# A change to a kernel

A Trainium2 kernel in raw Bass. Each change is traced through the code before it is run; then its result is given, and at the end why.

## The inputs

From the reference program:

~~~python
kernel_name = 'mk_vit_tower_cls_d2_tok_img768_r4_66144b'
~~~

The reference program's inputs, by name, type and shape:

~~~text
x: float32 [32, 3, 64, 64]
cls_tok: float32 [1, 1, 192]
L0_tok_W: float32 [192, 768]
L0_tok_b: float32 [192]
L0_attn_w_qkv: float32 [192, 576]
L0_attn_b_qkv: float32 [576]
L0_attn_w_l: float32 [12, 12]
L0_attn_b_l: float32 [12]
L0_attn_w_w: float32 [12, 12]
L0_attn_b_w: float32 [12]
L0_attn_w_proj: float32 [192, 192]
L0_attn_b_proj: float32 [192]
L0_ffn_norm_scale: float32 [192]
L0_ffn_gate_w: float32 [16, 192]
L0_ffn_gate_b: float32 [16]
L0_ffn_mlp1_w: float32 [16, 768, 192]
L0_ffn_mlp1_b: float32 [16, 768]
L0_ffn_mlp2_w: float32 [16, 192, 384]
L0_ffn_mlp2_b: float32 [16, 192]
L1_attn_Wb: float32 [192, 192]
L1_attn_bb: float32 [192]
L1_attn_Wd: float32 [192, 1]
L1_attn_bd: float32 [1]
L1_attn_Wi: float32 [192, 192]
L1_attn_bi: float32 [192]
L1_attn_gamma: float32 [192]
L1_attn_beta: float32 [192]
L1_ffn_router_w: float32 [192, 8]
L1_ffn_wi: float32 [8, 192, 768]
L1_ffn_wo: float32 [8, 768, 192]
~~~

## The kernel

This version passes the check below. Parts that the changes do not touch are left out, as marked.

~~~python
import math
from contextlib import ExitStack
import concourse.bass as bass
from concourse import mybir
F32 = mybir.dt.float32
F32R = mybir.dt.float32r
BF16 = mybir.dt.bfloat16
I32 = mybir.dt.int32
ALU = mybir.AluOpType
ACT = mybir.ActivationFunctionType
AX_X = mybir.AxisListType.X
IMAGES, PATCHES, DIM = 32, 16, 192
SEQ = PATCHES + 1
TOKENS = IMAGES * SEQ
IMG_TILE = 7
TILE = IMG_TILE * SEQ
NTILES = -(-IMAGES // IMG_TILE)
TILE_IMGS = [min(IMG_TILE, IMAGES - IMG_TILE * i) for i in range(NTILES)]
ROWS = [n * SEQ for n in TILE_IMGS]
HALF = TOKENS // 2
PAD_A = IMAGES // 2 - 2 * IMG_TILE
PAD_B = IMG_TILE - PAD_A
KA, KB = 128, DIM - 128
PIX = 768
PIXC = PIX // 128
HEADS, HDIM = 12, 16
HG = HEADS // 2
HROWS = HG * SEQ
HD = HG * HDIM
E0, F0, TOPK = 16, 384, 4
E1, F1 = 8, 768
# ... lines 32 to 37 left out
NBLK = DIM // 3
# ... lines 39 to 44 left out
def layout(blocks):
    at, out = 0, {}
# ... lines 47 to 53 left out
PK2, PK2_COLS = layout([
    ("scale", DIM), ("gb", E0), ("b1", E0 * 6), ("ball", 7), ("gamma", DIM), ("beta", DIM), ("sel", NBLK),
    ("wall_a", 7 * NBLK), ("gate_a", E0), ("rout_a", E1), ("wall_b", 7 * NBLK), ("gate_b", E0), ("rout_b", E1)])
SPLIT2 = 2 * (7 * NBLK + E0 + E1)
RW, RW_COLS = layout([
    ("ones", 128), ("bv", DIM), ("bw", HEADS * SEQ), ("b2", DIM)])
def build(nc, xp, tokw, rows, pk1, pk2, w0, w1, out):
    ctx = ExitStack()
    with ctx:
        def sb(name, shape, dt=F32, stack=ctx):
            return stack.enter_context(nc.sbuf_tensor(name, shape, dt))
        def sem(name):
            return ctx.enter_context(nc.semaphore(name))
        pk2_sb = sb("pk2_sb", [128, PK2_COLS])
        rows_sb = sb("rows_sb", [16, RW_COLS + KB])
        ident = sb("ident", [128, 128])
# ... lines 70 to 72 left out
        xt = sb("xt", [128, 2, TOKENS])
# ... lines 74 to 81 left out
        gl = sb("gl", [128, NTILES, E0])
# ... lines 83 to 90 left out
        count = sb("count", [128, NTILES])
        comb = sb("comb", [128, NTILES, E0])
# ... lines 93 to 98 stand in the diff
        at_col = sb("at_col", [128, 1])
        later = sb("later", [128, 128], BF16)
# ... lines 101 to 108 left out
        over = sb("over", [1, 4, E1])
        offs = sb("offs", [1, E1 + 2], I32)
        b1x = sb("b1x", [128, E0 * 6])
# ... lines 112 to 119 stand in the diff
        w1_lo = [sb(f"w1_lo{k}", [128, 2 * W1C], F32R) for k in range(2)]
        early = ExitStack()
        pk1_sb = sb("pk1_sb", [128, PK1_COLS], stack=early)
        xp_sb = sb("xp_sb", [128, PIXC * TOKENS], stack=early)
        tokw_sb = sb("tokw_sb", [128, PIXC + 1, DIM], stack=early)
        q_sb = sb("q_sb", [128, 2, TOKENS], stack=early)
        bv_rows = sb("bv_rows", [128, DIM], stack=early)
        wq_hi = sb("wq_hi", [128, 2, 3 * DIM], F32R, stack=early)
        wq_lo = sb("wq_lo", [128, 2, 3 * DIM], F32R, stack=early)
        k_sb = sb("k_sb", [128, 2, TOKENS], stack=early)
        v_pad = sb("v_pad", [128, NTILES, HEADS, 32], stack=early)
# ... lines 131 to 134 left out
        ssum = sb("ssum", [128, 4, IMAGES // 2], stack=early)
        srec = sb("srec", [128, 4, IMAGES // 2], stack=early)
# ... lines 137 to 142 stand in the diff
        bvec = sb("bvec", [128, 3, HALF], stack=scan)
        bsq = sb("bsq", [128, 3, HALF], stack=scan)
# ... lines 145 to 184 left out
        ps = ctx.enter_context(nc.psum_tensor("ps", [128, 8, 512], F32))
# ... lines 186 to 188 left out
        def p2(name, r=128):
            a, n = PK2[name]
            return pk2_sb[0:r, a:a + n]
        def p2_parts(name):
            (a, n), (b, _) = PK2[name + "_a"], PK2[name + "_b"]
            o = PK2["wall_a"][0]
            return [t[:, c - o:c - o + n] for t in (p2_hi, p2_lo) for c in (a, b)]
# ... lines 196 to 198 left out
        def tile_cols(i):
            return slice(TILE * i, TILE * i + ROWS[i])
        tokw_in, rows_in, pk1_in, pk2_in, ident_in = (sem(n) for n in ("tokw_in", "rows_in", "pk1_in", "pk2_in", "ident_in"))
        xp_in = [sem(f"xp_in{i}") for i in range(NTILES)]
        cleared = sem("cleared")
        tok_mm, dve_step = sem("tok_mm"), sem("dve_step")
        ln = [dict(mean=sem(f"ln{k}_mean"), sd=sem(f"ln{k}_sd"), xn=sem(f"ln{k}_xn")) for k in range(5)]
        tr = [dict(mm=sem(f"tr{k}_mm"), act=sem(f"tr{k}_act"), dve=sem(f"tr{k}_dve")) for k in range(5)]
        qk_mm, q_ready, k_ready, v_mm, v_ready = (sem(n) for n in ("qk_mm", "q_ready", "k_ready", "v_mm", "v_ready"))
        qd_ready, sc_mm, sco_ready, mixes_ready, lg_mm, lg_ready = (sem(n) for n in (
            "qd_ready", "sc_mm", "sco_ready", "mixes_ready", "lg_mm", "lg_ready"))
        lg_shift, exp_ready, prob_ready = (sem(n) for n in ("lg_shift", "exp_ready", "prob_ready"))
        mix_mm, abd_ready, abd_act, proj_mm = (
# ... lines 212 to 217 stand in the diff
        ct_mm, ct_ready, acc_ready, ot_mm = (sem(n) for n in ("ct_mm", "ct_ready", "acc_ready", "ot_mm"))
        comb_out, bc_mm, acc_tail = sem("comb_out"), sem("bc_mm"), sem("acc_tail")
        comb_in = [sem(f"comb_in{k}") for k in range(3)]
        moe = [dict(raw1=[sem(f"m{k}_raw1_{j}") for j in range(2)], raw2=[sem(f"m{k}_raw2_{j}") for j in range(2)],
                    **{n: sem(f"m{k}_{n}") for n in names})
               for k, names in enumerate((
                   ("w1_hi", "w1_lo", "w2_hi", "w2_lo", "up", "gact", "lin", "scaled", "clamp", "aval", "hid_hi", "hid_lo", "down"),
                   ("w1_hi", "w1_lo", "w2_hi", "w2_lo", "up", "hid_hi", "hid_lo", "down", "y_act", "y_dve")))]
        wall_mm, bvec_ready, dec_ready, inj_ready = (sem(n) for n in ("wall_mm", "bvec_ready", "dec_ready", "inj_ready"))
        nsq_ready, norm_ready, ang_ready, sin_ready = (
            sem(n) for n in ("nsq_ready", "norm_ready", "ang_ready", "sin_ready"))
        scan_step = [sem(f"scan_step{k}") for k in range(2)]
# ... lines 230 to 233 left out
        offs_ready, row_ready, rows_out, hs_in, o_ready, pool_step = (
            sem(n) for n in ("offs_ready", "row_ready", "rows_out", "hs_in", "o_ready", "pool_step"))
        shift4, habs_ready = sem("shift4"), sem("habs_ready")
        stored = sem("stored")
        SORT_BANKS = ((0, 1, 2), (3, 4, 5))
# ... lines 239 to 241 left out
        FINAL_BANKS = (0, 1, 2, 6, 3)
        ACC_BANKS = (0, 1, 2, 3)
# ... lines 244 to 249 stand in the diff
        ATTEND_BANKS = (0, 1, 2, 3, 4)
        PROJ_BANKS = (5, 6, 7, 0, 1)
        TURN_BANKS = {0: (0, 1, 2, 3, 4), 2: (2, 3, 4, 5, 6), 3: (1, 2, 3, 4, 5), 4: (5, 6, 7, 0, 1)}
# ... lines 253 to 258 stand in the diff
            dict(E=E1, C=C1, W2=W2C1, dram=w1, s=moe[1]),
        ]
# ... lines 261 to 267 left out
            period(n_experts - 1, 1, n_experts // 2 - 1, 2, True, False)
            period(n_experts, 0, n_experts // 2, 2, False, False)
# ... lines 270 to 277 stand in the diff
            for half in (slice(0, KB), slice(KB, 128)):
                sp.dma_start(pk1_sb[half, QKV_TAIL], pk1[0:KB, QKV_TAIL]).then_inc(qkv_in, 16)
            sp.dma_start(pk1_sb[:, QKV_AT.stop:PK1_COLS], pk1[:, QKV_AT.stop:PK1_COLS]).then_inc(pk1_in, 16)
            sp.dma_start(bv_rows[:], rows[0:1, RW["bv"][0]:RW["bv"][0] + DIM].partition_broadcast(128)).then_inc(bv_in, 16)
            sp.dma_start(rows_sb[:, 0:RW_COLS], rows).then_inc(rows_in, 16)
            sp.dma_start(wmix[HROWS:HROWS + 1, 0].rearrange("p g n -> p (g n)"),
                         rows[0:1, RW["bw"][0]:RW["bw"][0] + HEADS * SEQ]).then_inc(rows_in, 16)
            sp.dma_start(pk2_sb[:, 0:SPLIT2_TAIL.start], pk2[:, 0:SPLIT2_TAIL.start]).then_inc(pk2_in, 16)
            for half in (slice(0, KB), slice(KB, 128)):
                sp.dma_start(pk2_sb[half, SPLIT2_TAIL], pk2[0:KB, SPLIT2_TAIL]).then_inc(pk2_in, 16)
# ... lines 288 to 314 left out
            for b in range(2, BLOCKS):
                e, k = b, b % 2
                if b == E1:
                    sp.wait_ge(offs_ready, 3)
                    e = sp.value_load(offs[0:1, E1 + 1:E1 + 2], min_val=0, max_val=E1 - 1)
                sp.wait_ge(s["w1_hi"], 2 * b - 2)
                sp.wait_ge(s["w1_lo"], 2 * b - 2)
                load1(LAYERS[1], w1, e, k)
                sp.wait_ge(s["w2_hi"], 2 * b - 2)
                sp.wait_ge(s["w2_lo"], 4 * b - 4)
                load2(LAYERS[1], w1, e, k)
# ... lines 326 to 331 stand in the diff
                act.wait_ge(ln[k]["mean"], i + 1)
                if k == 0 and i == 0:
                    act.wait_ge(cleared, CLEARED)
                act.activation(sd[0:r, i:i + 1], mv[0:r, i, 1:2], ACT.Sqrt, bias=eps_t[0:r, :]).then_inc(ln[k]["sd"], 1)
            def high_turned(k, i):
                act.wait_ge(tr[k]["mm"], i + 1)
                act.activation(xs[:, :, tile_cols(i)], ps[:, TURN_BANKS[k][i], 0:256].rearrange("p (c t) -> p c t", c=2)
                               [:, :, 0:ROWS[i]], ACT.Copy).then_inc(tr[k]["act"], 1)
            def split_w1(layer, e, k, pair, reused):
                s = layer["s"]
                act.wait_ge(s["raw1"][k], 16 * pair + 16)
                if reused:
# ... lines 344 to 357 stand in the diff
            high_turned(0, 4)
            act.wait_ge(pk1_in, 16)
            for c in range(2):
                act.wait_ge(qk_mm, 2 * c + 2)
                act.activation(k_sb[0:HD, c, :].rearrange("p (a b) -> p a b", a=2), ps[0:HD, 4 * c + 2:4 * c + 4, 0:HALF],
                               ACT.Identity, bias=p1("bqk")[0:HD, 2 + c:3 + c]).then_inc(k_ready, 1)
            for i, r in enumerate(ROWS):
                act.wait_ge(v_mm, i + 1)
                act.activation(v_pad[0:r, i].rearrange("p (q o) (k d) -> p q (o k) d", o=2, k=2)[:, :, 0:4:3, :],
                               ps[0:r, i, 0:DIM].rearrange("p (q o d) -> p q o d", o=2, d=HDIM), ACT.Copy).then_inc(v_out, 1)
# ... lines 368 to 373 left out
            def mixed_out(n):
                act.wait_ge(lg_mm, n + 1)
                at = QUARTERS[n]
                act.activation(lg[0:HROWS, at, :], ps[0:HROWS, MIXED_BANKS[n], 0:HALF], ACT.Identity,
                               bias=p1("bl")[0:HROWS, at // 2:at // 2 + 1]).then_inc(lg_ready, 1)
            def exp_scores(n):
                act.wait_ge(lg_shift, n + 1)
                act.activation(prob[0:HROWS, QUARTERS[n], :], lg[0:HROWS, QUARTERS[n], :], ACT.Exp).then_inc(exp_ready, 1)
# ... lines 382 to 397 stand in the diff
            mixed_out(0)
# ... lines 399 to 415 stand in the diff
                act.wait_ge(ln[1]["mean"], i + 1)
                act.activation(rms[0:r, i:i + 1], mv[0:r, i, 1:2], ACT.Sqrt, scale=1.0 + EPS, bias=eps2_t[0:r, :])\
                   .then_inc(rms_sd, 1)
            def rms_scaled(i):
                r = ROWS[i]
# ... lines 421 to 445 stand in the diff
            def period0(p, k, pair, age, has_up, has_next):
                layer, s = LAYERS[0], moe[0]
# ... lines 448 to 512 left out
            def wall_out(func, dst, n, half):
                bank, a = 2 * (n // 2) + half, 64 * (n % 2)
# ... lines 515 to 528 left out
            for hh in range(2):
                for c in range(2):
                    bank, a, o = 4 + hh, 64 * c, 64 * hh
# ... lines 532 to 597 left out
            def y_out(b):
                s = moe[1]
                to = 0 if b == 0 else act.value_load(offs[0:1, b:b + 1], min_val=0, max_val=TOKENS)
# ... lines 601 to 624 left out
        def _(pool):
# ... lines 626 to 647 left out
            def low_w1(layer, e, k, pair, reused):
# ... lines 649 to 651 left out
                for n, a in enumerate((0, W1C)):
                    pool.wait_ge(s["w1_hi"], 2 * e + n + 1)
                    pool.tensor_tensor(w1_lo[k][:, a:a + W1C], raw1[k][:, a:a + W1C], w1_hi[k][:, a:a + W1C].bitcast(F32),
                                       ALU.subtract).then_inc(s["w1_lo"], 1)
            pool.wait_ge(pk1_in, 16)
            pool.wait_ge(ln[0]["xn"], NTILES)
            for i, r in enumerate(ROWS):
                pool.tensor_tensor(h[0:r, i, 0:DIM], h[0:r, i, 0:DIM], p1("bp", r), ALU.add).then_inc(hb_ready, 1)
            pool.wait_ge(bv_in, 16)
            for i, r in enumerate(ROWS):
                pool.wait_ge(v_out, i + 1)
                v = v_pad[0:r, i].rearrange("p (q o) (k d) -> p q (o k) d", o=2, k=2)[:, :, 0:4:3, :]
# ... lines 664 to 672 stand in the diff
            for n, (a, b) in enumerate(((1, 2), (2, 4), (4, E0))):
                pool.dma_start(comb_bc[:, a:b, :], comb_dram[a:b, :].rearrange("e t -> (e t)").partition_broadcast(128)
                               .rearrange("p (e t) -> p e t", t=TOKENS)).then_inc(comb_in[n], 16)
            pool.wait_ge(ln[1]["xn"], NTILES)
            for i, r in enumerate(ROWS):
                pool.tensor_tensor(h[0:r, i, 0:DIM], h[0:r, i, 0:DIM], xn[0:r, i, :], ALU.add).then_inc(hx_ready, 1)
            pool.wait_ge(ln[2]["xn"], NTILES)
            for i, r in enumerate(ROWS):
                pool.tensor_tensor(h[0:r, i, 0:DIM], h[0:r, i, 0:DIM], xn[0:r, i, :], ALU.add).then_inc(hx_ready, 1)
                pool.wait_ge(hx_ready, NTILES + 1 + i)
                pool.tensor_tensor(h[0:r, i, 0:DIM], h[0:r, i, 0:DIM], p2("beta", r), ALU.add).then_inc(base2_ready, 1)
# ... lines 684 to 700 left out
        def _(dve):
            own = [0]
            def mark(ins):
                own[0] += 1
                ins.then_inc(dve_step, 1)
            def then(ins):
                mark(ins)
                dve.wait_ge(dve_step, own[0])
# ... lines 709 to 712 left out
            def normalized(k, src, i):
# ... lines 714 to 717 left out
                dve.tensor_scalar(xn[0:r, i, :], src[0:r, i, 0:DIM], mv[0:r, i, 0:1], rstd[0:r, i:i + 1], ALU.subtract,
                                  ALU.mult).then_inc(s["xn"], 1)
            def low_turned(k, i):
                r, bank, cols = ROWS[i], TURN_BANKS[k][i], tile_cols(i)
# ... lines 722 to 730 stand in the diff
                    if i >= 1:
# ... lines 732 to 737 stand in the diff
            def router():
                s, E, top = rt[0], E0, TOPK
                g, x, c = gl[:], gexp[:], comb[:]
                over = [128, NTILES, E]
                bound = top8[:, :, top - 1:top].to_broadcast(over)
                def each(v):
                    return v.unsqueeze(2).to_broadcast(over)
                def normalize(v):
                    then(dve.tensor_reduce(gsum[:], v, AX_X, ALU.add))
# ... lines 747 to 756 stand in the diff
                    for i in range(NTILES):
                        mark(dve.max(top8[:, i, :], g[:, i, :]))
                    dve.wait_ge(dve_step, own[0])
                    mark(dve.tensor_tensor(same[0][:], g, bound, ALU.is_equal))
                    mark(dve.tensor_tensor(equal[:], g, bound, ALU.is_equal))
                    then(dve.tensor_tensor(above[:], g, bound, ALU.is_gt))
                    then(dve.tensor_reduce(count[:], above[:], AX_X, ALU.add))
# ... lines 764 to 771 left out
                def weights():
                    place = same[(E.bit_length() - 1) % 2][:]
                    then(dve.tensor_tensor(place, place, each(count[:]), ALU.add))
                    then(dve.scalar_tensor_tensor(place, place, float(top), equal[:], ALU.is_le, ALU.mult))
                    then(dve.tensor_tensor(place, place, above[:], ALU.add))
                    dve.wait_ge(s["exp"], 1)
                    then(dve.tensor_tensor(c, place, x, ALU.mult))
                    normalize(c)
                    dve.tensor_tensor(c, c, each(grec[:]), ALU.mult).then_inc(comb_ready, 1)
                return logits, largest, places, weights
            dve.memset(prob[96:128], 1.0).then_inc(cleared, 1)
            dve.wait_ge(cleared, CLEARED)
            def embedded(i):
# ... lines 785 to 794 stand in the diff
                dve.tensor_scalar(q_sb[0:HD, c, :].rearrange("p (a b) -> p a b", a=2), ps[0:HD, 4 * c:4 * c + 2, 0:HALF],
                                  p1("bqk")[0:HD, c:c + 1], HDIM ** -0.5, ALU.add, ALU.mult).then_inc(q_ready, 1)
                dve.wait_ge(q_ready, c + 1)
                for g in range(HG):
                    dve.tensor_scalar(qd[0:HD, c, :, g * SEQ:(g + 1) * SEQ], q_sb[0:HD, c, :].rearrange("p (b n) -> p b n", n=SEQ),
                                      p1("head")[0:HD, g:g + 1], None, ALU.mult).then_inc(qd_ready, 1)
            delta = p1("delta", HROWS).unsqueeze(1).to_broadcast([HROWS, 2 * HEADS, SEQ])
            for mix, name in ((lmix, "wl"), (wmix, "ww")):
# ... lines 803 to 808 stand in the diff
                x = lg[0:HROWS, at, :].rearrange("p (b m) -> p b m", m=SEQ)
                dve.wait_ge(lg_ready, n + 1)
                then(dve.tensor_reduce(smax[0:HROWS, at, :], x, AX_X, ALU.max))
                dve.tensor_tensor(x, x, smax[0:HROWS, at, :].unsqueeze(2).to_broadcast(by_image), ALU.subtract)\
                   .then_inc(lg_shift, 1)
            def normalize_probs(n):
                at = QUARTERS[n]
                y = prob[0:HROWS, at, :].rearrange("p (b m) -> p b m", m=SEQ)
                dve.wait_ge(exp_ready, n + 1)
                then(dve.tensor_reduce(ssum[0:HROWS, at, :], y, AX_X, ALU.add))
                then(dve.reciprocal(srec[0:HROWS, at, :], ssum[0:HROWS, at, :]))
                dve.tensor_tensor(y, y, srec[0:HROWS, at, :].unsqueeze(2).to_broadcast(by_image), ALU.mult)\
                   .then_inc(prob_ready, 1)
# ... lines 822 to 852 stand in the diff
                dve.wait_ge(proj_mm, i + 1)
                dve.wait_ge(hb_ready, i + 1)
                then(dve.tensor_tensor(h[0:r, i, 0:DIM], ps[0:r, PROJ_BANKS[i], 0:DIM], h[0:r, i, 0:DIM], ALU.add))
                row_stats(1, h, i)
                dve.wait_ge(ln[1]["mean"], i + 1)
                dve.scalar_tensor_tensor(xw[0:r, i, :], h[0:r, i, 0:DIM], mv[0:r, i, 0:1], p2("scale", r), ALU.subtract, ALU.mult)\
                   .then_inc(scaled_ready, 1)
            def rms_reciprocal(i):
                r = ROWS[i]
# ... lines 862 to 880 stand in the diff
            b1v = b1x[:].rearrange("p (e j) -> p e j", j=6)
            p2b = p2("b1").rearrange("p (e j) -> p e j", j=6)
            dve.tensor_copy(b1v[:, :, 0:C0], p2b[:, :, 0:C0]).then_inc(b1_ready, 1)
            dve.tensor_scalar(b1v[:, :, C0:6], p2b[:, :, C0:6], 1.0, None, ALU.add).then_inc(b1_ready, 1)
# ... lines 885 to 896 left out
            def period0(p, k, pair, age, has_up, has_next):
# ... lines 898 to 921 left out
                def low_w1_half(n):
                    a, to = n * W1C, moe[0 if has_next else 1]
# ... lines 924 to 995 left out
            def bvec_out(c):
                bank, a = 2 * (c // 2) + 1, 64 * (c % 2)
# ... lines 998 to 1110 left out
            for i, r in enumerate(ROWS):
                dve.wait_ge(cat_hi, i + 1)
                for to, of in ((slice(DIM, DIM + KB), slice(KA, DIM)), (slice(DIM + KB, 2 * DIM), slice(0, KA))):
                    dve.tensor_tensor(xcat[0:r, i, to], xn[0:r, i, of], xcat[0:r, i, of].bitcast(F32), ALU.subtract)\
                       .then_inc(cat_lo, 1)
# ... lines 1116 to 1124 stand in the diff
            then(dve.scalar_tensor_tensor(v, x, 0.0, falling[:], ALU.is_ge, ALU.mult))
            then(dve.tensor_reduce(count[:], v, AX_X, ALU.max))
            dve.tensor_tensor(hot[:].rearrange("p e t -> p t e"), falling_in[:], count[:].unsqueeze(2).to_broadcast(each),
# ... lines 1128 to 1130 left out
            of_hot = ps[0:TILE, PLACE_BANK, 0:E1 * NTILES].rearrange("p (e t) -> p t e", e=E1)
            then(dve.tensor_tensor(v[0:TILE], of_hot, hot[0:TILE].rearrange("p e t -> p t e"), ALU.mult))
            then(dve.tensor_reduce(place[0:TILE], v[0:TILE], AX_X, ALU.add))
            for half in range(2):
                for i, r in enumerate(ROWS):
                    cols = slice(half * HALF, (half + 1) * HALF)
# ... lines 1137 to 1147 left out
            def overflow():
                dve.wait_ge(offs_ready, 2)
                more, by, to, which = (over[:, n, :] for n in range(4))
# ... lines 1151 to 1163 left out
            def low(b, j):
                s, n, k = moe[1], C1 * b + j, b % 2
                cols = slice(j * HALF, (j + 1) * HALF)
# ... lines 1167 to 1181 left out
            def y_out(b):
                s = moe[1]
                to = 0 if b == 0 else dve.value_load(offs[0:1, b:b + 1], min_val=0, max_val=TOKENS)
# ... lines 1185 to 1218 left out
            for c, m in enumerate(SORTED):
                dve.wait_ge(ot_mm, NTILES + c + 1)
                dve.scalar_tensor_tensor(o_sb[0:m, c, :], ps[0:m, FINAL_BANKS[c], 0:DIM], hsrt[0:m, c, DIM:DIM + 1],
                                         hsrt[0:m, c, 0:DIM], ALU.mult, ALU.add).then_inc(o_ready, 1)
        @block.tensor
        def _(pe):
# ... lines 1225 to 1233 stand in the diff
            def x_split(k):
                pe.wait_ge(tr[k]["act"], NTILES)
                pe.wait_ge(tr[k]["dve"], 2 * NTILES)
            def group(dst, pairs):
                for n, (a, b) in enumerate(pairs):
                    ins = pe.matmul(dst, a, b, start=(n == 0), stop=(n == len(pairs) - 1), skip_group_check=True)
# ... lines 1240 to 1249 stand in the diff
            pe.wait_ge(ident_in, 16)
            norm_turned(0, 0, 0)
            embed(3)
            norm_turned(0, 0, 1)
            embed(4)
# ... lines 1255 to 1262 stand in the diff
                for n, (w, x) in enumerate(parts):
                    for hh in range(2):
# ... lines 1265 to 1275 stand in the diff
                w = slice(2 * DIM, 3 * DIM)
                group(ps[0:r, i, 0:DIM], [(x[:, tile_cols(i)], v) for v, x in products(
                    wq_hi[:, 0, w], wq_hi[:, 1, w], wq_lo[:, 0, w], wq_lo[:, 1, w])]).then_inc(v_mm, 1)
            pe.wait_ge(k_ready, 2)
            pe.wait_ge(q_ready, 2)
            def scores(n):
# ... lines 1282 to 1285 left out
                for b in range(IMAGES // 2):
                    img = ih * (IMAGES // 2) + b
                    ins = pe.matmul(ps[0:HROWS, SCORE_BANKS[n], b * SEQ:(b + 1) * SEQ], qd[0:HD, hf, img, :],
# ... lines 1289 to 1304 left out
            def mix(i):
                r = ROWS[i]
                pe.wait_ge(prob_ready, 2 if i < 2 else 4)
                pairs = []
                for hf, K in ((0, HROWS + 1), (1, HROWS)):
                    both = prob[0:K, 2 * hf:2 * hf + 2, :].rearrange("p a b -> p (a b)")
                    pairs.append((both[:, tile_cols(i)], wmix[0:K, hf].rearrange("p g n -> p (g n)")))
# ... lines 1312 to 1330 stand in the diff
            def rms_turned(i):
                pe.wait_ge(t_ready, i + 1)
                turned(2, xw, i)
# ... lines 1334 to 1365 stand in the diff
                return products(hi[:, a], hi[:, b], lo[:, a], lo[:, b])
            def up0(p, k, j, age):
# ... lines 1368 to 1373 left out
            def down0(e, k, j, last):
                s, c, hh = moe[0], j // 2, j % 2
                cols = slice(hh * HALF, (hh + 1) * HALF)
# ... lines 1377 to 1395 left out
            def broadcast_first():
                pe.wait_ge(ct_ready, 2)
                for hh in range(2):
                    ins = pe.matmul(ps[:, 2 + hh, 0:HALF], rw("ones"), comb_t[0:1, hh * HALF:(hh + 1) * HALF], start=True,
# ... lines 1400 to 1425 left out
            def summed_turned(i):
                at = ps[0:ROWS[i], OUT_BANKS[i], :]
# ... lines 1428 to 1453 left out
            def states_turned(i):
                r, a, b = ROWS[i], tile_cols(i).start, tile_cols(i).stop
                for c in range(3):
                    to = ps[0:r, i, c:DIM:3]
                    if b <= HALF:
                        ins = pe.transpose(to, of_token[0:64, at0 + a:at0 + b, c], ident[0:64, 0:64])
                    elif a >= HALF:
                        ins = pe.transpose(to, of_token[64:128, at0 + a - HALF:at0 + b - HALF, c], ident[64:128, 64:128])
                    else:
                        ins = pe.matmul(to, of_token[0:64, at0 + a:at0 + b, c], ident[0:64, 0:64], start=(c == 0), stop=False,
                                        skip_group_check=True)
                if a < HALF < b:
                    ins.then_inc(ht_first, 1)
                    pe.wait_ge(ht_first, 1)
                    for c in range(3):
                        ins = pe.matmul(ps[0:r, i, c:DIM:3], of_token[64:128, at0 + a - HALF:at0 + b - HALF, c],
# ... lines 1470 to 1489 left out
            pe.matmul(ps[0:128, PLACE_BANK, 0:slots], counts[:], later[0:slots, 0:slots], start=False, stop=True,
                      skip_group_check=True).then_inc(place_mm, 1)
            def sort(half):
                for i, r in enumerate(ROWS):
# ... lines 1494 to 1496 left out
                    for c in range(3):
                        ins = pe.matmul(ps[:, SORT_BANKS[half][c], 0:HALF], xcat[0:r, i, 128 * c:128 * c + 128],
                                        pick[0:r, i, half * HALF:(half + 1) * HALF], start=(i == 0), stop=(i == NTILES - 1),
                                        skip_group_check=True)
# ... lines 1501 to 1535 left out
            for p in range(BLOCKS + 1):
# ... lines 1537 to 1542 left out
                for j in range(C1):
# ... lines 1544 to 1547 left out
                    if j == 3 and p < BLOCKS - 1:
                        pe.wait_ge(offs_ready, 3 if p == BLOCKS - 2 else 2)
                        to = pe.value_load(offs[0:1, p + 1:p + 2], min_val=0, max_val=TOKENS)
# ... lines 1551 to 1553 left out
            for c, m in enumerate(SORTED):
                cols = slice(128 * c, 128 * c + m)
# ... lines 1556 to 1558 left out
def lay_out(a):
# ... lines 1560 to 1566 left out
    def pack(where, cols, parts, n=128):
        out = np.zeros((n, cols), np.float32)
        for name, (at, width) in where.items():
# ... lines 1570 to 1573 left out
    cols = np.zeros((PIX, IMAGES, SEQ), x.dtype)
    cols[:, :, 1:] = x
    cols = cols.reshape(PIXC, 128, TOKENS).transpose(1, 0, 2)
    xp = np.concatenate([cols[:, :, TILE * i:TILE * i + r].reshape(128, PIXC * r) for i, r in enumerate(ROWS)], axis=1)
    tokw = a["L0_tok_W"].T.reshape(PIXC, 128, DIM).transpose(1, 0, 2).reshape(128, PIXC * DIM)
# ... lines 1579 to 1581 left out
    tokw = np.concatenate([tokw, tokb], axis=1)
# ... lines 1583 to 1589 left out
    at = np.arange(HROWS)
# ... lines 1591 to 1603 left out
    wall_a, wall_b = ab(wall)
# ... lines 1605 to 1613 left out
    def expert_blocks(first, second):
        E, C = first.shape[0], second.shape[1] // 128
# ... lines 1616 to 1636 left out
~~~

## The check

Each version is built for the chip and then run in the instruction-level simulator with its race detector on. The run must end, and the outputs must be finite and agree with the reference within bounds. A version can fail by a data race, a semaphore race, a deadlock, NaN or inf, wrong values, a read of memory that it has not written, or a refusal by the build. The simulator fills memory that was never written with NaN and refuses most reads of bytes that still belong to an earlier tile. The race detector takes semaphore waits and drains, with what follows from them, as order. Queue order serves between TensorE's matmuls and transposes, except in the row-tile case below; on another engine it does not order a compute instruction's write after an earlier compute instruction's read, whatever the distance. It also counts as data races, when nothing orders them, two engines on one PSUM bank and 32-partition quadrant, reads included; two matmuls from different row tiles of one tiling mode into one bank and quadrant; and two Pool instructions in which different Q7 cores both read or both write the same 16 partitions, the cores being counted from each operand's start partition. A wait on an engine's compute instruction covers its earlier compute instructions. Most reads of SBUF or PSUM bytes last written under another tensor's name are refused, padding included.

## Change 1, to the kernel above

~~~diff
--- before.py
+++ after.py
@@ -93,6 +93,7 @@
         eps_t = sb("eps_t", [128, 1])
         eps2_t = sb("eps2_t", [128, 1])
         hpi_t = sb("hpi_t", [128, 1])
+        idle = sb("idle", [1, 4])
         eps_col, half_pi_col = eps_t[:, 0:1], hpi_t[:, 0:1]
         comb_t = sb("comb_t", [16, TOKENS])
         at_row = sb("at_row", [128, TOKENS])
@@ -112,8 +113,8 @@
         xs = sb("xs", [128, 2, TOKENS], F32R)
         xa_lo = sb("xa_lo", [128, TOKENS], F32R)
         xa_hi, xb_hl = xs[:, 0, :], xs[:, 1, :]
-        p2_hi = sb("p2_hi", [128, SPLIT2], F32R)
-        p2_lo = sb("p2_lo", [128, SPLIT2], F32R)
+        p2_hl = sb("p2_hl", [128, 2, SPLIT2], F32R)
+        p2_hi, p2_lo = p2_hl[:, 0, :], p2_hl[:, 1, :]
         raw1 = [sb(f"raw1_{k}", [128, 2 * W1C]) for k in range(2)]
         raw2 = [sb(f"raw2_{k}", [128, W2C1]) for k in range(2)]
         w1_hi = [sb(f"w1_hi{k}", [128, 2 * W1C], F32R) for k in range(2)]
@@ -137,6 +138,8 @@
         lmix = sb("lmix", [128, 2, HG * 2, SEQ], stack=early)
         wmix = sb("wmix", [128, 2, HG * 2, SEQ], stack=early)
         abd = [sb(f"abd{k}", [128, HEADS, TILE], stack=early) for k in range(3)]
+        n = HEADS * TILE
+        abd += [xp_sb[:, k * n:(k + 1) * n].rearrange("p (g t) -> p g t", g=HEADS) for k in range(2)]
         qd = sb("qd", [128, 2, IMAGES, HROWS], stack=early)
         early.close()
         scan = ExitStack()
@@ -212,6 +215,7 @@
             sem(n) for n in ("mix_mm", "abd_ready", "abd_act", "proj_mm"))
         rms_sd, rms_rs, scaled_ready, t_ready = (sem(n) for n in ("rms_sd", "rms_rs", "scaled_ready", "t_ready"))
         wq_split, p2_split, v_out, qkv_in, bv_in = (sem(n) for n in ("wq_split", "p2_split", "v_out", "qkv_in", "bv_in"))
+        wq_low = sem("wq_low")
         rt = [dict(mm=sem(f"rt{k}_mm"), shift=sem(f"rt{k}_shift"), exp=sem(f"rt{k}_exp")) for k in range(2)]
         comb_ready = sem("comb_ready")
         b1_ready, hx_ready, hb_ready = (sem(n) for n in ("b1_ready", "hx_ready", "hb_ready"))
@@ -244,6 +248,7 @@
         OUT_BANKS = (4, 5, 6, 7, 0)
         QUARTERS = (0, 2, 1, 3)
         CLEARED = 13
+        EMBED_FIRST = 3
         SCORE_BANKS = (5, 6, 7, 0)
         MIXED_BANKS = (1, 2, 3, 4)
         HEADS_BANKS = (5, 6, 7, 3, 4)
@@ -253,6 +258,8 @@
         QKV_AT = slice(PK1["wqkv_a"][0], PK1["wqkv_b"][0] + 3 * DIM)
         QKV_TAIL = slice(PK1["wqkv_b"][0], QKV_AT.stop)
         SPLIT2_TAIL = slice(PK2["wall_b"][0], PK2_COLS)
+        WQ_PARTS = (slice(0, DIM), slice(DIM, 2 * DIM), slice(2 * DIM, 3 * DIM))
+        wq_raw = pk1_sb[:, QKV_AT].rearrange("p (c n) -> p c n", c=2)
         GATE_MAX = LIMIT / (1.0 + math.exp(-1.702 * LIMIT))
         LAYERS = [
             dict(E=E0, C=C0, W2=W2C0, dram=w0, s=moe[0]),
@@ -270,8 +277,10 @@
         block = ctx.enter_context(nc.Block())
         @block.sync
         def _(sp):
-            sp.dma_start(tokw_sb[:], tokw.rearrange("p (c d) -> p c d", d=DIM)).then_inc(tokw_in, 16)
-            for i in range(NTILES):
+            tokw_c = tokw.rearrange("p (c d) -> p c d", d=DIM)
+            sp.dma_start(tokw_sb[:, 0:EMBED_FIRST, :], tokw_c[:, 0:EMBED_FIRST, :]).then_inc(tokw_in, 16)
+            sp.dma_start(tokw_sb[:, EMBED_FIRST:, :], tokw_c[:, EMBED_FIRST:, :]).then_inc(xp_in[0], 16)
+            for i in range(1, NTILES):
                 cols = slice(PIXC * TILE * i, PIXC * (TILE * i + ROWS[i]))
                 sp.dma_start(xp_sb[:, cols], xp[:, cols]).then_inc(xp_in[i], 16)
             sp.dma_start(pk1_sb[:, QKV_AT.start:QKV_TAIL.start], pk1[:, QKV_AT.start:QKV_TAIL.start]).then_inc(qkv_in, 16)
@@ -326,6 +335,9 @@
             sp.wait_ge(stored, 16 * len(SORTED))
         @block.scalar
         def _(act):
+            a, b = TILE * EMBED_FIRST, TILE * PIXC
+            act.dma_start(xp_sb[:, 0:a], xp[:, 0:a]).then_inc(tokw_in, 16)
+            act.dma_start(xp_sb[:, a:b], xp[:, a:b]).then_inc(xp_in[0], 16)
             act.dma_start(ident[:], pk1[:, 0:128]).then_inc(ident_in, 16)
             def root(k, i):
                 r = ROWS[i]
@@ -344,14 +356,21 @@
                     act.wait_ge(s["up"], 6 * e - 6)
                 for a in (0, W1C):
                     act.activation(w1_hi[k][:, a:a + W1C], raw1[k][:, a:a + W1C], ACT.Copy).then_inc(s["w1_hi"], 1)
+            def high_wq(n):
+                if n == 0:
+                    act.wait_ge(qkv_in, 48)
+                act.activation(wq_hi[:, :, WQ_PARTS[n]], wq_raw[:, :, WQ_PARTS[n]], ACT.Copy).then_inc(wq_split, 1)
+            def table(func, n):
+                act.activation(idle[:, n:n + 1], eps_t[0:1, :], func)
             root(0, 0)
             root(0, 1)
             root(0, 2)
             high_turned(0, 0)
+            high_wq(0)
+            high_wq(1)
             root(0, 3)
             high_turned(0, 1)
-            act.wait_ge(qkv_in, 48)
-            act.activation(wq_hi[:].rearrange("p c n -> p (c n)"), pk1_sb[:, QKV_AT], ACT.Copy).then_inc(wq_split, 1)
+            high_wq(2)
             root(0, 4)
             high_turned(0, 2)
             high_turned(0, 3)
@@ -382,16 +401,18 @@
             def spread(i):
                 r, ni = ROWS[i], TILE_IMGS[i]
                 act.wait_ge(mix_mm, i + 1)
-                if i >= 3:
-                    act.wait_ge(tr[1]["mm"], i - 2)
                 for b in range(ni):
-                    ins = act.activation(abd[i % 3][0:r, :, b * SEQ:(b + 1) * SEQ],
+                    ins = act.activation(abd[i][0:r, :, b * SEQ:(b + 1) * SEQ],
                                          ps[0:r, HEADS_BANKS[i], 0:HEADS * SEQ].rearrange("p (g n) -> p g n", n=SEQ),
                                          ACT.Copy, scale=p1("mask", r)[:, b:b + 1])
                 ins.then_inc(abd_act, 1)
             def attended_out(i):
                 act.wait_ge(tr[1]["mm"], i + 1)
-                act.activation(xt[:, 0, tile_cols(i)], ps[:, ATTEND_BANKS[i], 0:ROWS[i]], ACT.Copy).then_inc(tr[1]["act"], 1)
+                act.activation(xt[:, :, tile_cols(i)], ps[:, ATTEND_BANKS[i], 0:256].rearrange("p (c t) -> p c t", c=2)
+                               [:, :, 0:ROWS[i]], ACT.Copy).then_inc(tr[1]["act"], 1)
+            act.wait_ge(pk2_in, 48)
+            act.activation(p2_hi, pk2_sb[:, PK2["wall_a"][0]:PK2_COLS], ACT.Copy).then_inc(p2_split, 1)
+            table(ACT.Exp, 0)
             scores_out(0)
             scores_out(1)
             scores_out(2)
@@ -399,17 +420,17 @@
             mixed_out(1)
             exp_scores(0)
             exp_scores(1)
-            act.wait_ge(pk2_in, 48)
-            act.activation(p2_hi[:], pk2_sb[:, PK2["wall_a"][0]:PK2_COLS], ACT.Copy).then_inc(p2_split, 1)
             scores_out(3)
             mixed_out(2)
+            exp_scores(2)
             mixed_out(3)
-            exp_scores(2)
             exp_scores(3)
+            spread(0)
             spread(1)
             attended_out(0)
+            spread(3)
             attended_out(1)
-            spread(3)
+            table(ACT.Sqrt, 1)
             attended_out(2)
             def rms_root(i):
                 r = ROWS[i]
@@ -421,25 +442,25 @@
                 act.wait_ge(rms_rs, i + 1)
                 act.wait_ge(scaled_ready, i + 1)
                 act.activation(xw[0:r, i, :], xw[0:r, i, :], ACT.Copy, scale=rrms[0:r, i:i + 1]).then_inc(t_ready, 1)
+            rms_root(0)
             attended_out(3)
-            rms_root(0)
-            attended_out(4)
             rms_scaled(0)
             rms_root(1)
+            attended_out(4)
             rms_scaled(1)
             rms_root(2)
+            rms_scaled(2)
             high_turned(2, 0)
-            rms_scaled(2)
             rms_root(3)
+            rms_scaled(3)
             high_turned(2, 1)
-            rms_scaled(3)
             rms_root(4)
+            rms_scaled(4)
             high_turned(2, 2)
-            rms_scaled(4)
             high_turned(2, 3)
+            high_turned(2, 4)
             act.wait_ge(ln[1]["mean"], NTILES)
             act.activation(sd[:], mv[:, :, 1], ACT.Sqrt, bias=eps_col).then_inc(ln[1]["sd"], 1)
-            high_turned(2, 4)
             def exps(k, E):
                 act.wait_ge(rt[k]["shift"], 1)
                 act.activation((comb if k else gexp)[:, :, 0:E], gexp[:, :, 0:E], ACT.Exp).then_inc(rt[k]["exp"], 1)
@@ -664,9 +685,6 @@
                 pool.tensor_tensor(v, v, bv_rows[0:r, :].rearrange("p (q o d) -> p q o d", o=2, d=HDIM), ALU.add).then_inc(v_ready, 1)
             low_w1(LAYERS[0], 0, 0, 0, False)
             low_w1(LAYERS[0], 1, 1, 0, False)
-            pool.wait_ge(p2_split, 1)
-            pool.tensor_tensor(p2_lo[:], pk2_sb[:, PK2["wall_a"][0]:PK2_COLS], p2_hi[:].bitcast(F32), ALU.subtract)\
-                .then_inc(p2_split, 1)
             pool.wait_ge(ct_ready, 2)
             pool.dma_start(comb_dram[:, :], comb_t[:]).then_inc(comb_out, 16)
             pool.wait_ge(comb_out, 16)
@@ -722,9 +740,9 @@
                 dve.wait_ge(tr[k]["act"], i + 1)
                 dve.tensor_tensor(xa_lo[:, cols], ps[:, bank, 0:r], xs[:, 0, cols].bitcast(F32), ALU.subtract)\
                    .then_inc(tr[k]["dve"], 1)
-                dve.tensor_tensor(xs[64:128, 1, cols], ps[64:128, bank, 128:128 + r], xs[64:128, 1, cols].bitcast(F32),
+                dve.tensor_tensor(xs[KB:128, 1, cols], ps[0:KB, bank, 128:128 + r], xs[0:KB, 1, cols].bitcast(F32),
                                   ALU.subtract).then_inc(tr[k]["dve"], 1)
-            def layer_norm(k, t, src, opened):
+            def layer_norm(k, t, src, opened, between=None):
                 for i in range(NTILES):
                     opened(i)
                     row_stats(k, src, i)
@@ -732,6 +750,8 @@
                         normalized(k, src, i - 1)
                     if i >= 3:
                         low_turned(t, i - 3)
+                    if between and i >= 2:
+                        between(i - 2)
                 normalized(k, src, NTILES - 1)
                 for i in range(2, NTILES):
                     low_turned(t, i)
@@ -747,10 +767,11 @@
                     then(dve.reciprocal(grec[:], gsum[:]))
                 def logits():
                     dve.wait_ge(s["mm"], NTILES)
-                    bank = ps[:, 3, 0:NTILES * E].rearrange("p (t e) -> p t e", e=E)
+                    bank = ps[:, 3, 0:NTILES * 2 * E].rearrange("p (t a e) -> p t a e", a=2, e=E)
                     for tiles, m in ((slice(0, 4), TILE), (slice(4, 5), ROWS[4])):
-                        then(dve.tensor_tensor(gl[0:m, tiles, :], bank[0:m, tiles, :], p2("gb", m).unsqueeze(1)
-                                               .to_broadcast([m, tiles.stop - tiles.start, E]), ALU.add))
+                        mark(dve.tensor_reduce(gl[0:m, tiles, :], bank[0:m, tiles].rearrange("p t a e -> p t e a"), AX_X, ALU.add))
+                    dve.wait_ge(dve_step, own[0])
+                    then(dve.tensor_tensor(g, g, p2("gb").unsqueeze(1).to_broadcast(over), ALU.add))
                     then(dve.tensor_reduce(gmax[:], g, AX_X, ALU.max))
                     dve.tensor_tensor(x, g, each(gmax[:]), ALU.subtract).then_inc(s["shift"], 1)
                 def largest():
@@ -785,10 +806,12 @@
                 r = ROWS[i]
                 dve.wait_ge(tok_mm, i + 1)
                 then(dve.tensor_tensor(h[0:r, i, 0:DIM], ps[0:r, i, 0:DIM], tokw_sb[0:r, PIXC, :], ALU.add))
-            layer_norm(0, 0, h, embedded)
-            dve.wait_ge(wq_split, 1)
-            dve.tensor_tensor(wq_lo[:].rearrange("p c n -> p (c n)"), pk1_sb[:, QKV_AT],
-                              wq_hi[:].rearrange("p c n -> p (c n)").bitcast(F32), ALU.subtract).then_inc(wq_split, 1)
+            def low_wq(n):
+                at = WQ_PARTS[n]
+                dve.wait_ge(wq_split, n + 1)
+                dve.tensor_tensor(wq_lo[:, :, at], wq_raw[:, :, at], wq_hi[:, :, at].bitcast(F32), ALU.subtract).then_inc(wq_low, 1)
+            layer_norm(0, 0, h, embedded, lambda n: low_wq(n) if n < 2 else None)
+            low_wq(2)
             dve.wait_ge(pk1_in, 16)
             for c in range(2):
                 dve.wait_ge(qk_mm, 2 * c + 1)
@@ -803,6 +826,9 @@
                 dve.tensor_tensor(mix[0:HROWS].rearrange("p a g n -> p (a g) n"),
                                   p1(name, HROWS).unsqueeze(2).to_broadcast([HROWS, 2 * HEADS, SEQ]), delta, ALU.mult)\
                    .then_inc(mixes_ready, 1)
+            dve.wait_ge(p2_split, 1)
+            dve.tensor_tensor(p2_lo, pk2_sb[:, PK2["wall_a"][0]:PK2_COLS], p2_hi.bitcast(F32), ALU.subtract)\
+               .then_inc(p2_split, 1)
             by_image = [HROWS, IMAGES // 2, SEQ]
             def shift(n):
                 at = QUARTERS[n]
@@ -822,31 +848,22 @@
             def spread(i):
                 r, ni = ROWS[i], TILE_IMGS[i]
                 dve.wait_ge(mix_mm, i + 1)
-                if i >= 3:
-                    dve.wait_ge(tr[1]["mm"], i - 2)
                 by = [r, HEADS, ni, SEQ]
-                dve.tensor_tensor(abd[i % 3][0:r, :, 0:r].rearrange("p g (b n) -> p g b n", n=SEQ),
+                dve.tensor_tensor(abd[i][0:r, :, 0:r].rearrange("p g (b n) -> p g b n", n=SEQ),
                                   ps[0:r, HEADS_BANKS[i], 0:HEADS * SEQ].rearrange("p (g n) -> p g n", n=SEQ).unsqueeze(2)
                                   .to_broadcast(by),
                                   p1("mask", r)[:, 0:ni].unsqueeze(1).unsqueeze(3).to_broadcast(by), ALU.mult)\
                    .then_inc(abd_ready, 1)
-            def attended_out(i):
-                dve.wait_ge(tr[1]["act"], i + 1)
-                dve.tensor_copy(xt[0:KB, 1, tile_cols(i)], ps[0:KB, ATTEND_BANKS[i], 128:128 + ROWS[i]]).then_inc(tr[1]["dve"], 1)
             shift(0)
             shift(1)
             normalize_probs(0)
             normalize_probs(1)
-            spread(0)
             shift(2)
             shift(3)
             normalize_probs(2)
             normalize_probs(3)
             spread(2)
-            attended_out(0)
-            attended_out(1)
             spread(4)
-            attended_out(2)
             dve.wait_ge(pk2_in, 48)
             def attended(i):
                 r = ROWS[i]
@@ -862,19 +879,17 @@
                 dve.wait_ge(rms_sd, i + 1)
                 dve.reciprocal(rrms[0:r, i:i + 1], rms[0:r, i:i + 1]).then_inc(rms_rs, 1)
             attended(0)
-            attended_out(3)
+            attended(1)
             rms_reciprocal(0)
-            attended(1)
-            attended_out(4)
+            attended(2)
             rms_reciprocal(1)
-            attended(2)
+            attended(3)
             rms_reciprocal(2)
+            attended(4)
+            rms_reciprocal(3)
             low_turned(2, 0)
-            attended(3)
-            rms_reciprocal(3)
+            rms_reciprocal(4)
             low_turned(2, 1)
-            attended(4)
-            rms_reciprocal(4)
             low_turned(2, 2)
             low_turned(2, 3)
             low_turned(2, 4)
@@ -1116,9 +1131,9 @@
             each = [128, NTILES, E1]
             g, x, v = gl[:, :, 0:E1], gexp[:, :, 0:E1], same[0][:, :, 0:E1]
             dve.wait_ge(rt[1]["mm"], NTILES)
-            bank = ps[:, 6, 0:NTILES * E1].rearrange("p (t e) -> p t e", e=E1)
-            mark(dve.tensor_copy(gl[0:TILE, 0:4, 0:E1], bank[0:TILE, 0:4, :]))
-            then(dve.tensor_copy(gl[0:ROWS[4], 4, 0:E1], bank[0:ROWS[4], 4, :]))
+            bank = ps[:, 6, 0:NTILES * 2 * E1].rearrange("p (t a e) -> p t a e", a=2, e=E1)
+            mark(dve.tensor_reduce(gl[0:TILE, 0:4, 0:E1], bank[0:TILE, 0:4].rearrange("p t a e -> p t e a"), AX_X, ALU.add))
+            then(dve.tensor_reduce(gl[0:ROWS[4], 4:5, 0:E1], bank[0:ROWS[4], 4:5].rearrange("p t a e -> p t e a"), AX_X, ALU.add))
             then(dve.tensor_reduce(gmax[:], g, AX_X, ALU.max))
             dve.tensor_tensor(x, g, gmax[:].unsqueeze(2).to_broadcast(each), ALU.subtract).then_inc(rt[1]["shift"], 1)
             dve.wait_ge(rt[1]["shift"], 1)
@@ -1225,9 +1240,7 @@
             def turned(k, src, i):
                 r, b = ROWS[i], TURN_BANKS[k][i]
                 pe.transpose(ps[:, b, 0:r], src[0:r, i, 0:128], ident[0:r, 0:r])
-                pe.transpose(ps[0:KB, b, 128:128 + r], src[0:r, i, 128:DIM], ident[0:r, 0:r])
-                pe.matmul(ps[KB:128, b, 128:128 + r], src[0:r, i, 128:DIM], ident[0:r, 0:r], start=True, stop=True,
-                          skip_group_check=True).then_inc(tr[k]["mm"], 1)
+                pe.transpose(ps[0:KB, b, 128:128 + r], src[0:r, i, 128:DIM], ident[0:r, 0:r]).then_inc(tr[k]["mm"], 1)
             def norm_turned(k, t, i):
                 pe.wait_ge(ln[k]["xn"], i + 1)
                 turned(t, xn, i)
@@ -1240,10 +1253,16 @@
                 return ins
             def embed(i):
                 r, a = ROWS[i], PIXC * TILE * i
-                pe.wait_ge(xp_in[i], 16)
-                group(ps[0:r, i, 0:DIM], [(xp_sb[:, a + c * r:a + (c + 1) * r], tokw_sb[:, c, :]) for c in range(PIXC)])\
-                    .then_inc(tok_mm, 1)
-            pe.wait_ge(tokw_in, 16)
+                if i == 0:
+                    pe.wait_ge(tokw_in, 32)
+                else:
+                    pe.wait_ge(xp_in[i], 16)
+                for c in range(PIXC):
+                    if i == 0 and c == EMBED_FIRST:
+                        pe.wait_ge(xp_in[0], 32)
+                    ins = pe.matmul(ps[0:r, i, 0:DIM], xp_sb[:, a + c * r:a + (c + 1) * r], tokw_sb[:, c, :], start=(c == 0),
+                                    stop=(c == PIXC - 1), skip_group_check=True)
+                ins.then_inc(tok_mm, 1)
             embed(0)
             embed(1)
             embed(2)
@@ -1255,8 +1274,6 @@
             norm_turned(0, 0, 2)
             norm_turned(0, 0, 3)
             norm_turned(0, 0, 4)
-            x_split(0)
-            pe.wait_ge(wq_split, 2)
             def products(hi_a, hi_b, lo_a, lo_b):
                 return [(hi_a, xa_hi), (hi_b, xb_hl), (hi_a, xa_lo), (lo_a, xa_hi), (lo_b, xb_hl)]
             def by_halves(dsts, parts):
@@ -1265,11 +1282,23 @@
                         ins = pe.matmul(dsts[hh], w, x[:, hh * HALF:(hh + 1) * HALF], start=(n == 0), stop=(n == len(parts) - 1),
                                         skip_group_check=True)
                 return ins
-            for n, (c, which) in enumerate(((0, 0), (0, 1), (1, 0), (1, 1))):
-                w0_ = which * DIM + c * HD
+            def query_key(n, hh):
+                w0_ = (n % 2) * DIM + (n // 2) * HD
                 w = slice(w0_, w0_ + HD)
-                by_halves([ps[0:HD, 2 * n + hh, 0:HALF] for hh in range(2)],
-                          products(wq_hi[:, 0, w], wq_hi[:, 1, w], wq_lo[:, 0, w], wq_lo[:, 1, w])).then_inc(qk_mm, 1)
+                return group(ps[0:HD, 2 * n + hh, 0:HALF], [(p, x[:, hh * HALF:(hh + 1) * HALF]) for p, x in products(
+                    wq_hi[:, 0, w], wq_hi[:, 1, w], wq_lo[:, 0, w], wq_lo[:, 1, w])])
+            pe.wait_ge(tr[0]["act"], 3)
+            pe.wait_ge(tr[0]["dve"], 6)
+            pe.wait_ge(wq_low, 2)
+            query_key(0, 0)
+            query_key(1, 0)
+            x_split(0)
+            query_key(0, 1).then_inc(qk_mm, 1)
+            query_key(1, 1).then_inc(qk_mm, 1)
+            for n in (2, 3):
+                query_key(n, 0)
+                query_key(n, 1).then_inc(qk_mm, 1)
+            pe.wait_ge(wq_low, 3)
             for i, r in enumerate(ROWS):
                 pe.wait_ge(q_ready, (1, 1, 1, 1, 2)[i])
                 pe.wait_ge(k_ready, (0, 0, 1, 1, 1)[i]) if i >= 2 else None
@@ -1312,19 +1341,18 @@
                 group(ps[0:r, HEADS_BANKS[i], 0:HEADS * SEQ], pairs).then_inc(mix_mm, 1)
             def attend(i):
                 r = ROWS[i]
-                if i in (1, 3):
-                    pe.wait_ge(abd_act, (i + 1) // 2)
+                if i in (2, 4):
+                    pe.wait_ge(abd_ready, i // 2)
                 else:
-                    pe.wait_ge(abd_ready, i // 2 + 1)
+                    pe.wait_ge(abd_act, (1, 2, 0, 3)[i])
                 for q in range(HEADS // 2):
                     at, c = 32 * (q % 4), 128 * (q // 4)
                     ins = group(ps[at:at + 32, ATTEND_BANKS[i], c:c + r],
-                                [(v_pad[0:r, i, g, :], abd[i % 3][0:r, g, 0:r]) for g in (2 * q, 2 * q + 1)])
+                                [(v_pad[0:r, i, g, :], abd[i][0:r, g, 0:r]) for g in (2 * q, 2 * q + 1)])
                 ins.then_inc(tr[1]["mm"], 1)
             def project(i):
                 r = ROWS[i]
                 pe.wait_ge(tr[1]["act"], i + 1)
-                pe.wait_ge(tr[1]["dve"], i + 1)
                 group(ps[0:r, PROJ_BANKS[i], 0:DIM], [
                     (xt[0:KA, 0, tile_cols(i)], p1("wp_a")),
                     (xt[0:KB, 1, tile_cols(i)], p1("wp_b", KB))]).then_inc(proj_mm, 1)
@@ -1334,32 +1362,40 @@
             pe.wait_ge(mixes_ready, 2)
             pe.wait_ge(rows_in, 32)
             pe.wait_ge(cleared, CLEARED)
-            mix(0)
             mix_scores(2)
             mix_scores(3)
+            mix(0)
+            mix(1)
             pe.wait_ge(v_ready, NTILES)
-            mix(1)
+            mix(2)
             attend(0)
-            attend(1)
-            mix(2)
             mix(3)
             mix(4)
+            attend(1)
+            project(0)
             attend(2)
-            project(0)
             project(1)
             attend(3)
             project(2)
             attend(4)
             project(3)
+            rms_turned(0)
             project(4)
-            for i in range(NTILES):
+            for i in range(1, NTILES):
                 rms_turned(i)
             x_split(2)
             pe.wait_ge(p2_split, 2)
             def route(name, n, bank, done):
+                at_a, at_b = (PK2[name + part][0] - PK2["wall_a"][0] for part in ("_a", "_b"))
+                both_a, both_b = (p2_hl[:, :, a:a + n] for a in (at_a, at_b))
                 for i, r in enumerate(ROWS):
-                    group(ps[0:r, bank, i * n:(i + 1) * n], [(x[:, tile_cols(i)], w) for w, x in products(*p2_parts(name))])\
-                        .then_inc(done, 1)
+                    to, cols = ps[0:r, bank, 2 * n * i:2 * n * i + 2 * n], tile_cols(i)
+                    pe.matmul(to.rearrange("p (a n) -> p a n", a=2), xa_hi[:, cols], both_a, start=True, stop=False,
+                              skip_group_check=True)
+                    pe.matmul(to.rearrange("p (a n) -> p a n", a=2), xb_hl[:, cols], both_b, start=False, stop=False,
+                              skip_group_check=True)
+                    pe.matmul(to[:, 0:n], xa_lo[:, cols], p2_hi[:, at_a:at_a + n], start=False, stop=True, skip_group_check=True)\
+                      .then_inc(done, 1)
             route("gate", E0, 3, rt[0]["mm"])
             def w1_products(hi, lo, col):
                 a, b = slice(col, col + 128), slice(W1C + col, W1C + col + 128)
~~~

### Trace

1. The hunks, in order.
- New `idle` [1,4]; `p2_hi` and `p2_lo` become views of `p2_hl`.
- `abd` gains two views of `xp_sb`; new `wq_low`, `EMBED_FIRST`, `WQ_PARTS`, `wq_raw`.
- SP and ACT split the `tokw` and tile-0 `xp` loads over `tokw_in` and `xp_in[0]`.
- ACT: `high_wq` in three parts, `table`, `spread` on `abd[i]` without the `tr[1]["mm"]` wait, `attended_out` copying both halves, earlier `p2_hi` copy, reordering.
- Pool loses the `p2_lo` subtraction; DVE gains it.
- DVE: `low_turned` reads partitions 0:64; `low_wq`; `logits` and router 1 reduce over `a`; `attended_out` and `spread(0)` removed; reordering.
- PE: `turned` drops the matmul into `ps[KB:128, b, 128:128 + r]`; new `embed`, `query_key`, `attend` waits, order and `route`.

2. Split loads. `tokw_in` gets 16 from SP (chunks 0:3) and 16 from ACT (`xp` columns 0:357); the printed wait is 32. `xp_in[0]` gets 16 plus 16 and is waited at 32 before `c == 3`, whose columns start at 3·119 = 357. Both waits are for the full count. The bias chunk `tokw_sb[:, PIXC]` is read by DVE after `tok_mm` 1, which follows both waits.

3. `turned` and `high_turned`. The unchanged ACT copy reads `ps[:, bank, 0:256]` on all 128 partitions, columns 0:r and 128:128+r. PE now writes the second range only on partitions 0:64. Has anything written `ps[64:128, bank, 128:128+r]` before? For k=0 the banks are 0 to 4, where `embed(i)` wrote `ps[0:r, i, 0:192]`.
- i=0: r=119, the read covers columns 128:247 on partitions 64:128. `embed(0)` wrote partitions 0:119, columns below 192. The first transpose wrote columns 0:119. Partitions 64:128 × columns 192:247 and partitions 119:128 × columns 128:192 have no printed writer.
- i=4: r=68, columns 128:196; partitions 68:128 have no printed writer.

`high_turned(0, 0)` is the fourth compute step on ACT, so only an early clear could fill these bytes. `CLEARED = 13` counts clears. One printed increment is `dve.memset(prob[96:128], 1.0)`; the other twelve are left out. The left-out block that opens the Pool program (626 to 647) cannot clear PSUM, since the Trainium skill, page "PSUM — Partial Sum Buffer", states that GpSimd has no access to it. The printed DVE stream goes from its memset straight to `layer_norm`, and `CLEARED` is unchanged. On the printed lines, ACT reads unwritten PSUM in `high_turned(0, 0)` on every schedule.

4. Where those values go. The copy puts NaN fill into `xs[64:128, 1, 0:119]`. `low_turned` waits `tr[k]["act"] >= i + 1` and overwrites `xs[KB:128, 1, cols]` from `ps[0:KB]` minus `xs[0:KB]`, both written. PE reads `xs` after `tr[0]["dve"]` 6 for the first half (tiles 0 to 2 reach column 357, above 272) and after `x_split(0)` for the second. So the NaN does not reach a matmul. The fault is the read itself, with NaN passing through ACT on the way. The DVE instruction has one PSUM and one SBUF input, both at partition 0, and a 64-partition output at 64, the start of a quadrant.

5. `attended_out` on ACT. It now reads `ps[:, ATTEND_BANKS[i], 128:128+r]` on 128 partitions. `attend` writes column 128 for q=4,5 at `at` 0 and 32, so only partitions 0:64. For bank 0, `query_key(0,0)` wrote partitions 0:96, columns 0:272, and v wrote 0:119 × 0:192. The score matmul writes 0:102 × 0:272. Partitions 119:128, and 102:119 above column 192, again have no printed writer, because the removed matmul was the one that filled them. `project` reads only `xt[0:KB, 1]`. This is a second unwritten read, met later.

6. `abd[3]`, `abd[4]` in `xp_sb`. n = 12·119 = 1428, so two views take 2856 of 6·544 = 3264 columns, under the name `xp_sb`. `spread(3)` waits `mix_mm` 4 and `spread(4)` waits 5; these PE increments follow every `embed` matmul. `spread(3)` writes columns 0:7·17 = 119 for all heads and `spread(4)` writes 0:68, which is what `attend` reads. Each slot is used once, so the removed reuse waits are not needed.

7. `attend` waits. ACT spreads 0, 1, 3 give `abd_act` 1, 2, 3, matching `(1, 2, 0, 3)[i]`. DVE spreads 2, 4 give `abd_ready` 1, 2, matching `i // 2`.

8. Banks in the new PE order.
- `mix(0)` (bank 5) waits `prob_ready` 2; DVE reaches `normalize_probs(1)` without needing `mix_scores(2)`. `mix_scores` itself is left out.
- `mix(3)` and `mix(4)` write banks 3 and 4 after `mix(2)` waited `prob_ready` 4, which follows `mixed_out(2)` and `mixed_out(3)`.
- `project(0)` writes bank 5 after `abd_act` covered `spread(0)`; `project(1)` and `project(2)` follow `abd_act` 2 and `abd_ready` 1.
- `attend(3)` and `attend(4)` overwrite banks 3 and 4 after their own spreads.
- `project(3)` writes bank 0 after `tr[1]["act"]` 4.
- `rms_turned(0)` writes bank 2 after `t_ready` 1; `rms_scaled(0)` follows `attended_out(3)` on ACT. ACT needs `attended(0)` and `rms_reciprocal(0)`, and DVE's `attended(1)` needs `project(1)`, already issued. No cycle forms.
- `rms_turned(3)` (bank 5) and `rms_turned(4)` (bank 6) wait on `t_ready`, which follows DVE's `attended` reads.

9. Early `query_key`. `query_key(0,0)` writes bank 0 and `query_key(1,0)` bank 2. The waits `act` 3 and `dve` 6 cover the readers of tiles 0 to 2. DVE runs `low_wq(0)` at i=2, `low_wq(1)` at i=3, after `wq_split` 1 and 2; ACT reaches these after `high_turned(0, 0)`, which needs `normalized(0)` at i=1. `root(0, 3)` needs the mean from i=3, written before `low_wq(1)`. `low_turned(1)` at i=4 needs `high_turned(0, 1)`, which follows. The v matmuls wait `wq_low` 3. All of these waits can be met.

10. `table` and `p2_split`. `table` writes disjoint columns of `idle` and reads `eps_t[0:1]` after ACT's `cleared` wait. `p2_split` goes 1 on ACT, then 2 on DVE; PE waits 2. ACT needs only `pk2_in` 48 first.

11. `route`. For gate, each tile takes 32 columns, 160 in all, in bank 3. The first matmul of each tile starts and writes all 2n columns; the later two accumulate. The next tile's start clears bits only after the earlier group has finished. The sum over `a` gives the five former products plus nothing extra. The bias add now reads `gl` on all 128 partitions, as the unchanged `gmax` reduce does; the writer of the tail rows is left out.

12. Weighing. The semaphore counts, slots and bank orders traced above close. The certain finding is step 3: the removed matmul was the only printed writer of `ps[64:128, bank, 128:128+r]`, and the unchanged ACT copy still reads that range at the first tile. Step 5 repeats it later. The values are overwritten or unused, so the outputs would stay finite, and a pass remains possible if the run tolerates a copy of unwritten PSUM. A stop on NaN on the way is the other alternative. The forecast is a read of unwritten memory in `high_turned(0, 0)`.

Verdict before the run: it reads memory that it has not written, or goes out of bounds (chance of passing: 33 in 100).

### Result

The version read memory that it had not written, or went out of bounds.

~~~text
RuntimeError: Attempt to read data for psum tensor ps (id: 1) accessed memory that's partially uninitialized
~~~

## Trying a fix

Step 3 found this: the partially uninitialized read of `ps` is the ACT copy in `high_turned(0, 0)`, over partitions 64:128 that `turned` no longer fills. Step 5 names the same slip in `attended_out`. Both copies need their second half limited to `0:KB`, which covers what later readers use.

~~~diff
--- before.py
+++ after.py
@@ -348,6 +348,7 @@
             def high_turned(k, i):
                 act.wait_ge(tr[k]["mm"], i + 1)
-                act.activation(xs[:, :, tile_cols(i)], ps[:, TURN_BANKS[k][i], 0:256].rearrange("p (c t) -> p c t", c=2)
-                               [:, :, 0:ROWS[i]], ACT.Copy).then_inc(tr[k]["act"], 1)
+                act.activation(xs[:, 0, tile_cols(i)], ps[:, TURN_BANKS[k][i], 0:ROWS[i]], ACT.Copy)
+                act.activation(xs[0:KB, 1, tile_cols(i)], ps[0:KB, TURN_BANKS[k][i], 128:128 + ROWS[i]], ACT.Copy)\
+                   .then_inc(tr[k]["act"], 1)
             def split_w1(layer, e, k, pair, reused):
                 s = layer["s"]
@@ -409,6 +410,7 @@
             def attended_out(i):
                 act.wait_ge(tr[1]["mm"], i + 1)
-                act.activation(xt[:, :, tile_cols(i)], ps[:, ATTEND_BANKS[i], 0:256].rearrange("p (c t) -> p c t", c=2)
-                               [:, :, 0:ROWS[i]], ACT.Copy).then_inc(tr[1]["act"], 1)
+                act.activation(xt[:, 0, tile_cols(i)], ps[:, ATTEND_BANKS[i], 0:ROWS[i]], ACT.Copy)
+                act.activation(xt[0:KB, 1, tile_cols(i)], ps[0:KB, ATTEND_BANKS[i], 128:128 + ROWS[i]], ACT.Copy)\
+                   .then_inc(tr[1]["act"], 1)
             act.wait_ge(pk2_in, 48)
             act.activation(p2_hi, pk2_sb[:, PK2["wall_a"][0]:PK2_COLS], ACT.Copy).then_inc(p2_split, 1)
~~~

Each copy now reads only what `turned` or `attend` wrote. The increment sits on the second copy, so its wait covers the first and every count stays the same. `low_turned` still supplies `xs[KB:128, 1]`, ordered after the copy and so after earlier PE readers. The risk left is a second fault hidden behind this early stop, in the overlay of `abd`, the bank order or a left-out reader; the printed lines show none, so a pass is likelier. Chance of passing: 77 in 100.

The patched version passed the check.

The patched version passes, so no refused read of `ps` is left. It was not run on a chip. The patch cures the fault: neither copy takes the unwritten bytes, and no wait is added. It gives up the single copy per tile, in `high_turned` and in the widened `attended_out`, for two ACT instructions. Both edits ran together, so the run does not prove either one alone. The message names only the tensor `ps`; that the run stopped in `high_turned(0, 0)` follows from the order of the printed lines.

## Why change 1 failed

The simulator refuses a read of PSUM bytes that nothing has written, whatever becomes of the values. Before the change the matmul into `ps[KB:128, b, 128:128 + r]` filled the upper half for `high_turned`, and `attended_out` was protected by its shape: ACT took columns 0:r, and DVE took columns 128:128+r on `0:KB` only.

`low_turned` overwrites `xs[KB:128, 1, cols]` before PE reads it, and `project` reads only `xt[0:KB, 1]`. On the printed lines only the checker objects (chip: not run).

The trace in hindsight. Step 3 decided it, by the real cause, and its ranges for tile 0 recount correctly.

Step 12 is false in "the only printed writer of `ps[64:128, bank, 128:128+r]`": for tile 0, `embed(0)` also writes partitions 64:119 × columns 128:192. The removed matmul alone covered the whole range. Step 4's "puts NaN fill into `xs[64:128, 1, 0:119]`" is too wide for the same reason: partitions 64:119 × columns 0:64 of it would get values of `embed(0)`.

Step 3 rested on left-out lines, the twelve unprinted `cleared` increments; the message fits its reading that they leave read bytes of `ps` unwritten. Steps 8 and 11 rested on the unprinted `mix_scores` and the unprinted writer of `gl`'s tail rows; the patched version's simulator pass raises neither.

The result settles both doubts of step 12: a copy of unwritten PSUM is not tolerated, and the run stops at the read, not at a NaN.

To carry over. When a change removes a matmul or transpose into PSUM, or widens a read of PSUM, list the partitions × columns that each remaining reader takes and name an earlier writer for all of them. The check asks for this even for bytes whose copies are later overwritten or never used.
